# A change to a kernel

A Trainium2 kernel in raw Bass. Each change is traced through the code before it is run; then its result is given, and at the end why.

## The inputs

From the reference program:

~~~python
kernel_name = 'mk_adaln_d1_jaxref_r8_700f6c'
~~~

The reference program's inputs, by name, type and shape:

~~~text
L0_attn_hidden_states: float32 [4, 1024, 128]
L0_attn_Wqkv: float32 [384, 128]
L0_attn_bqkv: float32 [384]
L0_attn_Wd: float32 [128, 128]
L0_attn_bd: float32 [128]
L0_ffn_Wq: float32 [512, 128]
L0_ffn_keys: float32 [4, 128, 2, 64]
L0_ffn_down_embed: float32 [2048, 128]
L0_ffn_up_embed: float32 [2048, 128]
L0_ffn_Wg: float32 [512, 128]
L0_ffn_Wu: float32 [512, 128]
L0_ffn_Wd: float32 [128, 512]
L0_c: float32 [4, 128]
L0_wmod: float32 [128, 768]
~~~

## The kernel

This version passes the check below. Parts that the changes do not touch are left out, as marked.

~~~python
import concourse.bass as bass
from concourse import mybir
from contextlib import ExitStack
F32 = mybir.dt.float32
BF16 = mybir.dt.bfloat16
U32 = mybir.dt.uint32
ALU = mybir.AluOpType
ACT = mybir.ActivationFunctionType
AX = mybir.AxisListType
B, S, D = 4, 1024, 128
P = 128
NI = S // P
H, HD = 16, 8
G2 = H // 2
SCALE = HD ** -0.5
EPS = 1e-5
INTER, RH, NKEY, NEXP, TOPK = 512, 4, 128, 2048, 8
HALF = 64
NB = 32
NC = P // NB
KR = 48
SLOTS = RH * TOPK + 1
PIECE = SLOTS // 3
BIG = -1.0e30
C_ID, C_MASK, C_BONES = 0, P, 2 * P
C_COS = C_BONES + H
C_SIN = C_COS + S
C_DZ = C_SIN + S
C_IOTA = C_DZ + HD + 1
C_ALL = C_IOTA + TOPK
def constants():
# ... lines 32 to 35 left out
    row = np.arange(P)
    hh, d, g2 = row // 64, row // 8 % 8, row % 8
    c[row, C_BONES + 2 * g2 + hh] = 1.0
    t = np.arange(S, dtype=np.float32)
    cos, sin = np.cos(t), np.sin(t)
# ... lines 41 to 43 left out
    c[:, C_IOTA:C_IOTA + TOPK] = np.arange(TOPK)
    return c
def adaln_block(nc, x, wqkv, bqkv, wd, bd, wq, keys, down, up, wg, wu, wd2, cc, wmod, cst_in, out):
    ctx = ExitStack()
    with ctx:
        def sb(name, shape, dt=F32, at=ctx):
            return at.enter_context(nc.sbuf_tensor(name, shape, dt))
        def sem(name):
            return ctx.enter_context(nc.semaphore(name))
        def dram(name, shape, dt):
            return nc.dram_tensor(name, shape, dt, kind="Internal").ap()
        qs_d = dram("qs_d", [B, 2, KR, G2, S], BF16)
        ks_d = dram("ks_d", [B, 2, KR, G2, S], BF16)
        ed_d = dram("ed_d", [2, B, P, G2, 2, P], F32)
        rd_d = dram("rd_d", [B, NC, H, NB], F32)
# ... lines 59 to 68 left out
        pb = [ctx.enter_context(nc.psum_tensor(f"pb{i}", [P, 1024], F32)) for i in range(4)]
        names = (
            "w_in", "tab_in", "c_ready", "wt_ps", "wt_sb", "silu_c", "scb", "mod_ps", "mod_sb", "setup_dve", "pool_c", "bias_ps",
            "h_ready", "hT_ps", "hT_sb", "var_ready", "sd_ready", "proj", "rope", "parts", "parts_st", "prod_ready",
            "ld_ps", "ld_sb", "v_ps", "v_sb",
            "m_ld", "kd_ld", "ke_ld", "ke2_ld", "q_ld", "max_lg", "max_red", "mx_ready", "mT_done", "qm_ready", "e_lg", "exp_done",
            "av_done", "ed_masked", "ed_st", "ast_ready", "ast2_ready", "ast3_ready", "r_done", "rT_sb", "rn_ps", "r_evac",
            "rd_ready", "rdT_ps", "rdT_sb", "rd_st", "x_ld", "r_ld", "es_ready", "z_ready", "z_st",
# ... lines 77 to 83 left out
        def link(eng, ins, own, count):
            count[0] += 1
            ins.then_inc(own, 1)
            eng.wait_ge(own, count[0])
        def run(parts):
            for _ in parts:
                pass
        def wait_alone(eng, what, value, passed):
            eng.wait_ge(s[what], value)
            eng.sem_inc(s[passed], 1)
        att = ExitStack()
        km = sb("km", [P, G2, S], BF16, at=att)
        ke = sb("ke", [P, G2, S], BF16, at=att)
        kd = sb("kd", [P, G2, P], BF16, at=att)
        qa = sb("qa", [P, G2, P], BF16, at=att)
        mx = sb("mx", [P, G2, P], BF16, at=att)
        qm = sb("qm", [P, G2, P], BF16, at=att)
        mraw = sb("mraw", [P, H, 2], at=att)
        mfin = sb("mfin", [P, H], at=att)
        et = sb("et", [P, 2, 8, P], at=att)
        ast = sb("ast", [P, NI - 1, H, HD + 1], at=att)
        v_all = sb("v_all", [P, B, NI, H, HD], at=att)
        ldg = sb("ldg", [P, B, NI, H], at=att)
        identb = sb("identb", [P, P], BF16, at=att)
        maskb = sb("maskb", [P, P], BF16, at=att)
        prep = ExitStack()
        wnat = sb("wnat", [P, 24, D], at=prep)
# ... lines 111 to 147 left out
        rr = sb("rr", [P, B, H, HD], at=att)
        acur = sb("acur", [P, B, H, HD], at=att)
        att.close()
        ffn = ctx
        pr = sb("pr", [P, PIECE, D], at=ffn)
        pu = sb("pu", [P, 2, PIECE, D], at=ffn)
        h2 = sb("h2", [P, 2, B, D], at=ffn)
        h2T = sb("h2T", [P, B, P], at=ffn)
        st2 = sb("st2", [P, B, 6], at=ffn)
        mv2 = sb("mv2", [P, B, 2], at=ffn)
        sd2 = sb("sd2t", [P, B], at=ffn)
        rs2 = sb("rs2", [P, B], at=ffn)
        sg = sb("sgt", [P, 2, 512], at=ffn)
        qT = sb("qT", [P, 4, B, P], at=ffn)
        sv = sb("sv", [P, 2, B, RH, TOPK], at=ffn)
        iv = sb("iv", [P, 2, B, RH, TOPK], U32, at=ffn)
        ivf = sb("ivf", [P, 2, B * RH, TOPK], at=ffn)
        scs = sb("scs", [P, B * RH, TOPK], at=ffn)
        pos = sb("pos", [P, B * RH, TOPK], U32, at=ffn)
        pab = sb("pab", [P, 2, B * RH * TOPK], U32, at=ffn)
        pabf = sb("pabf", [P, 2, B * RH * TOPK], at=ffn)
        isel = sb("isel", [P, 2, B * RH * TOPK], at=ffn)
        ef = sb("ef", [P, B * RH * TOPK], at=ffn)
        ei = sb("ei", [P, 2, B * RH * TOPK], U32, at=ffn)
        wsub = sb("wsub", [P, B * RH, TOPK], at=ffn)
        wex = sb("wex", [P, B * RH, TOPK], at=ffn)
        wsum = sb("wsum", [P, B * RH], at=ffn)
        wrs = sb("wrs", [P, B * RH], at=ffn)
        coef = sb("coef", [P, 2, B, SLOTS], at=ffn)
        wd_s = sb("wd_s", [P, SLOTS], at=ffn)
        ws = sb("ws", [P, SLOTS], at=ffn)
        wc = sb("wc", [P, 2, SLOTS], at=ffn)
        ot = sb("ot", [P, 2, D], at=ffn)
        grid = sb("grid", [P, B * RH * TOPK * TOPK], at=ffn)
        gbuf = sb("gbuf", [P, 2, SLOTS, 2 * D], at=ffn)
        tf = sg[:, 0, :].rearrange("p (b d) -> p b d", b=B)
        ac = sg[:, 1, :].rearrange("p (b d) -> p b d", b=B)
        aT = qT[:, 0, :, :]
        hid = cst[:, C_COS:C_COS + INTER * B].rearrange("p (c b n) -> p c b n", c=4, b=B)
        allsc = grid[:, :].rearrange("p (m a c) -> p m a c", a=TOPK, c=TOPK)
        oh = grid[:, :].rearrange("p (m a) -> p m a", a=TOPK)
        def chunks_before(i):
            return 4 * sum(2 * (j + 1) for j in range(i))
        def chunk(i, b, n):
            return chunks_before(i) + b * (2 * (i + 1)) + n
        def mcount(i):
            return H * (1 if i < 4 else 2)
        def mlg(i, b, n):
            return 4 * sum(mcount(j) for j in range(i)) + b * mcount(i) + n
        def off(i, b, n):
            return 4 * sum(2 * j for j in range(i)) + b * (2 * i) + n
        def blocks(i, n):
            res = []
            for k in range(4):
                for hh in range(2):
                    g2, j = (4 * n + k, i) if n < 2 else (4 * (n % 2) + k, (n - 2) // 2)
                    res.append((hh * 4 + k, g2, hh, j))
            return res
        rT = pb[3][:, 0:512].rearrange("p (g n) -> p g n", g=4)
        rback = pb[3][:, 512:1024].rearrange("p (g q d) -> p g q d", g=4, q=4)
        solver = [pb[1 + m // 2][:, (m % 2) * 512:(m % 2) * 512 + 2 * D].rearrange("p (w h d) -> p w h d", w=2, h=H) for m in range(B)]
        px = [t[:, 0] for t in solver]
        pacc = [t[:, 1] for t in solver]
        gathered, out_st = ("gathered_even", "gathered_odd"), ("out_even", "out_odd")
        def run_units(eng, unit):
            with eng.Fori(0, NI // 2 - 1) as two:
                unit(2 * two, 0, True)
                unit(2 * two + 1, 1, True)
            unit(NI - 2, 0, True)
            unit(NI - 1, 1, False)
        block = ctx.enter_context(nc.Block())
        NSETUP_IN = [0]
        @block.sync
        def _(sp):
            w = s["w_in"]
            def ld(dst, src):
                sp.dma_start(dst, src).then_inc(w, 16)
                NSETUP_IN[0] += 1
            ld(cst[:, :], cst_in)
            ld(wnat[:, 0:3, :], wqkv.rearrange("(t p) d -> p t d", p=P))
            ld(wnat[:, 3, :], wd)
            ld(wnat[:, 4:8, :], wq.rearrange("(t p) d -> p t d", p=P))
            ld(wnat[:, 8:12, :], wg.rearrange("(t p) d -> p t d", p=P))
            ld(wnat[:, 12:16, :], wu.rearrange("(t p) d -> p t d", p=P))
            ld(wnat[:, 16:20, :], wd2.rearrange("p (t d) -> p t d", d=P))
            kn = wnat[:, 20:24, :].rearrange("k (q m) (e n) -> k q m e n", q=2, e=2)
            for h in range(RH):
                ld(kn[:, :, h // 2, h % 2, :], keys[h])
            ld(wrow[:, :], bqkv.rearrange("(a n) -> a n", a=1))
            ld(bdrow[:, :], bd.rearrange("(a n) -> a n", a=1))
            with nc.allow_non_contiguous_dma(reason="512 elements"):
                ld(cT[:, :], cc.rearrange("b k -> k b"))
# ... lines 240 to 245 left out
            with sp.Fori(0, B) as b:
                for qk, dst, order in ((0, qs_d, (0, 0, 1, 1, 0, 2)), (1, ks_d, (0, 1, 0, 1, 2, 0))):
                    sp.wait_ge(s["parts"], 2 * b + qk + 1)
                    for hh in range(2):
                        for r, part in enumerate(order):
                            sp.dma_start(dst[b, hh, r * HD:(r + 1) * HD, :, :].rearrange("d g s -> (d g) s"),
                                         qkp[64 * hh:64 * hh + 64, qk, part, :]).then_inc(s["parts_st"], 16)
            sp.wait_ge(s["parts_st"], 16 * 24 * B + 16)
            sp.wait_ge(s["pool_c"], 1)
            sp.sem_inc(s["ed_st"], 16)
            steps = [(i, b) for i in range(NI) for b in range(B)]
            def load_km(i, b):
                for hh in range(2):
                    sp.dma_start(km[64 * hh:64 * hh + KR, :, 0:(i + 1) * P], ks_d[b, hh, :, :, 0:(i + 1) * P]).then_inc(s["m_ld"], 16)
            def load_qa(i, b):
                for hh in range(2):
                    sp.dma_start(qa[64 * hh:64 * hh + KR, :, :], qs_d[b, hh, :, :, i * P:(i + 1) * P]).then_inc(s["q_ld"], 16)
            def load_kd(i, b):
                for hh in range(2):
                    sp.dma_start(kd[64 * hh:64 * hh + KR, :, :], ks_d[b, hh, :, :, i * P:(i + 1) * P]).then_inc(s["kd_ld"], 16)
            def load_ke(i, b, part):
                half = (i + 1) // 2
                j0, j1 = ((0, half), (half, i))[part]
                for hh in range(2):
                    sp.dma_start(ke[64 * hh:64 * hh + KR, :, j0 * P:j1 * P], ks_d[b, hh, :, :, j0 * P:j1 * P]
                                 ).then_inc(s[("ke_ld", "ke2_ld")[part]], 16)
            load_km(0, 0)
# ... lines 273 to 276 left out
            def start_of_step(n):
                i, b = steps[n]
                if n + 1 < len(steps):
                    sp.wait_ge(s["qm_ready"], n + 1)
                    load_qa(*steps[n + 1])
                if i > (i + 1) // 2:
                    sp.wait_ge(s["e_lg"], chunk(i, b, 0))
                    load_ke(i, b, 1)
                if n + 1 < len(steps):
                    sp.wait_ge(s["e_lg"], chunk(i, b, 1) + 1)
                    load_kd(*steps[n + 1])
            def diagonal_to_inversion(i, b):
                sp.wait_ge(s["ed_st"], 16 * (4 * i + b + 2))
                for c in range(NC):
                    sp.dma_start(xb[b * 32 + c * 8:b * 32 + c * 8 + 8, :, :, :],
                                 ed_d[i % 2, b, c * NB:(c + 1) * NB, :, :, c * NB:(c + 1) * NB].rearrange("j g e i -> g e j i")
                                 ).then_inc(s["x_ld"], 16)
            for n, (i, b) in enumerate(steps):
                after = steps[n + 1] if n + 1 < len(steps) else None
                if b or not i:
                    start_of_step(n)
                if b:
# ... lines 299 to 303 left out
                if after:
                    if after[0]:
                        sp.wait_ge(s["e_lg"], chunk(i, b, 2 + 2 * min((after[0] + 1) // 2, i) - 1) + 1)
                        load_ke(*after, 0)
                    if n + 2 < len(steps):
                        sp.wait_ge(s["mx_ready"], n + 2)
                        load_km(*steps[n + 2])
# ... lines 311 to 342 left out
        def _(g):
            nc.gpsimd.memset(ones1[:, :], 1.0).then_inc(s["c_ready"], 1)
            nc.gpsimd.memset(km[:, :, :], 1.0).then_inc(s["c_ready"], 1)
            nc.gpsimd.memset(ke[:, :, :], 1.0).then_inc(s["c_ready"], 1)
            nc.gpsimd.memset(kd[:, :, :], 1.0).then_inc(s["c_ready"], 1)
            nc.gpsimd.memset(qa[:, :, :], 0.0).then_inc(s["c_ready"], 1)
            nc.gpsimd.memset(mx[:, :, :], 0.0).then_inc(s["c_ready"], 1)
            nc.gpsimd.memset(a_all[:, :, :, :, :], 1.0).then_inc(s["c_ready"], 1)
# ... lines 351 to 356 left out
                def copy_a(b, j0, j1, done):
                    nc.gpsimd.tensor_copy(ast[:, j0:j1, :, :], a_all[:, b, j0:j1, :, :]).then_inc(s[done], 1)
                def mask(b):
                    wait_alone(g, "exp_done", chunk(i, b, 1) + 1 + 2, "passed_pool")
                    nc.gpsimd.affine_select(out=ed[:, :, :, :], in_=ed[:, :, :, :], compare_op=ALU.is_ge, fill=zero, base=0,
                                            pattern=[[0, 2], [0, G2], [1, P]], channel_multiplier=-1).then_inc(s["ed_masked"], 1)
# ... lines 363 to 384 left out
            with g.Fori(0, NI // 2) as two:
                for u in range(2):
                    i = 2 * two + u
                    wait_alone(g, "idx_ready", i + 1, "passed_pool")
                    for t in range(B):
                        wait_alone(g, "g_free", 4 * i + t + 1, "passed_pool")
                        for k in range(SLOTS - 1):
                            nc.gpsimd.indirect_dma_start(gbuf[:, t % 2, k, :], None, table,
                                                         bass.IndirectOffsetOnAxis(ei[:, u, t * 32 + k:t * 32 + k + 1], 0),
                                                         bounds_check=last_gathered, oob_is_err=False).then_inc(s[gathered[t % 2]], 16)
        @block.scalar
        def _(a):
# ... lines 397 to 404 left out
            def deviations(b):
                a.wait_ge(s["var_ready"], b + 1)
                nc.scalar.activation(sd[:, :], rs[:, :], ACT.Sqrt).then_inc(s["sd_ready"], 1)
            def turned(b):
                a.wait_ge(s["hT_ps"], b + 1)
                nc.scalar.activation(hT[:, :], pb[0][:, :], ACT.Copy).then_inc(s["hT_sb"], 1)
            def values(b, more):
                if more:
                    deviations(b + 1)
                a.wait_ge(s["v_ps"], b + 1)
                nc.scalar.activation(v_all[:, b, :, :, :].rearrange("p i h d -> p (i h d)"), pb[0][:, :], ACT.Copy).then_inc(s["v_sb"], 1)
                if more:
                    turned(b + 1)
                a.wait_ge(s["ld_ps"], b + 1)
                nc.scalar.activation(ldg[:, b, :, :].rearrange("p i h -> p (i h)"), pb[3][:, 0:NI * H], ACT.Copy).then_inc(s["ld_sb"], 1)
            deviations(0)
            turned(0)
            with a.Fori(0, B - 1) as b:
                values(b, True)
            values(B - 1, False)
            a.sem_inc(s["exp_done"], 2)
            def exps(i, b, split=False):
                step = 4 * i + b
                for n in range(2 * (i + 1)):
                    if split and n == 2 * i:
                        yield
                    a.wait_ge(s["e_lg"], chunk(i, b, n) + 1)
                    src = pb[1 + n % 2][:, :].rearrange("p (e k i) -> p e k i", e=2, k=4)
                    if n < 2:
                        if n == 0:
                            a.wait_ge(s["ed_st"], 16 * (step + 1))
                        dst = ed[:, 4 * n:4 * n + 4, :, :].rearrange("p k e i -> p e k i")
                    else:
                        a.wait_ge(s["av_done"], off(i, b, n - 2) + 1)
                        dst = et[:, n % 2, :, :].rearrange("p (e k) i -> p e k i", e=2)
# ... lines 440 to 442 left out
            def nothing(k):
                pass
            def attention_out(i, between):
                nc.scalar.activation(ac.rearrange("p b (h d) -> p b h d", d=HD), a_all[:, :, i, :, 0:HD], ACT.Copy).then_inc(s["ac_ready"], 1)
                between(0)
                a.wait_ge(s["at_ps"], i + 1)
                nc.scalar.activation(aT.rearrange("p b n -> p (b n)"), pb[0][:, 0:512], ACT.Copy).then_inc(s["at_sb"], 1)
                between(1)
                a.wait_ge(s["var2"], i + 1)
                nc.scalar.activation(sd2[:, :], rs2[:, :], ACT.Sqrt).then_inc(s["sd2"], 1)
                between(2)
                a.wait_ge(s["h2T_ps"], i + 1)
                nc.scalar.activation(h2T[:, :, :].rearrange("p b n -> p (b n)"), pb[0][:, 0:512], ACT.Copy).then_inc(s["h2T_sb"], 1)
            def gates_queries(i, between):
                for c in range(4):
                    a.wait_ge(s["gu_ps"], 4 * i + c + 1)
                    if c >= 2:
                        a.wait_ge(s["act"], 4 * i + c - 1)
                    nc.scalar.activation(sg[:, c % 2, :], pb[1 + c % 2][:, 0:512], ACT.Silu).then_inc(s["sg"], 1)
                    if c < 3:
                        between(c)
                for c in range(4):
                    a.wait_ge(s["q_ps"], 4 * i + c + 1)
                    nc.scalar.activation(qT[:, c, :, :].rearrange("p b n -> p (b n)"), pb[0][:, (c % 2) * 512:(c % 2) * 512 + 512], ACT.Copy).then_inc(s["q_sb"], 1)
            def selection(i, between):
                for k in range(3):
                    between(k)
                a.wait_ge(s["sub_ready"], i + 1)
                nc.scalar.activation(wex[:, :, :], wsub[:, :, :], ACT.Exp).then_inc(s["ex_ready"], 1)
            first = None
            for i in range(NI):
                if i:
                    run(first)
                with a.Fori(1 if i else 0, B - 1) as b:
                    run(exps(i, b))
                a.wait_ge(s["mx_ready"], 4 * (i + 1))
                nc.scalar.activation(es[:, :, :], esub[:, :, :], ACT.Exp, scale=SCALE).then_inc(s["es_ready"], 1)
                run(exps(i, B - 1))
                if i < NI - 1:
                    first = exps(i + 1, 0, True)
                    next(first)
                else:
                    attention_out(0, nothing)
                    gates_queries(0, nothing)
# ... lines 487 to 495 left out
            def unit(i, u, more):
                for t in range(B):
                    a.wait_ge(s["dots"], 4 * i + t + 1)
                    nc.scalar.activation(ws[:, :], wd_s[:, :], ACT.Silu).then_inc(s["silu_w"], 1)
                    def weigh(k):
                        if k == 0:
                            a.wait_ge(s["wc_ready"], 4 * i + t + 1)
                        a.wait_ge(s["pu_used"], 3 * (4 * i + t) + k + 1)
                        for m in range(PIECE):
                            slot = k * PIECE + m
                            last = nc.scalar.activation(pu[:, (3 * t + k) % 2, m, :], gbuf[:, t % 2, slot, D:2 * D], ACT.Copy,
                                                        scale=wc[:, t % 2, slot:slot + 1])
                        last.then_inc(s["pu_ready"], 1)
# ... lines 509 to 511 left out
                    elif more and t == 2:
                        selection(i + 1, weigh)
                    else:
                        for k in range(3):
                            weigh(k)
# ... lines 517 to 519 left out
        def _(pe):
            mm = nc.tensor.matmul
            pe.wait_ge(s["w_in"], 16 * NSETUP_IN[0])
            for n in range(6):
                if n >= 4:
                    pe.wait_ge(s["wt_sb"], n - 3)
                for t in range(4):
                    last = mm(pb[n % 4][:, t * P:(t + 1) * P], wnat[:, 4 * n + t, :], ident, start=True, stop=True)
                last.then_inc(s["wt_ps"], 1)
            pe.wait_ge(s["scb"], 1)
            pe.wait_ge(s["wt_sb"], 6)
            for b in range(B):
                mm(pb[b][:, 0:512], scb[:, b, :], wm[:, 0:512], start=True, stop=True)
                mm(pb[b][:, 512:768], scb[:, b, :], wm[:, 512:768], start=True, stop=True).then_inc(s["mod_ps"], 1)
            pe.wait_ge(s["c_ready"], 7)
            pe.wait_ge(s["setup_dve"], 1)
            pe.wait_ge(s["mod_sb"], B)
            for n in range(4):
                last = mm(pb[3][:, n:n + 1], brow[0:1, n, :], ones1[0:1, 0:1], start=True, stop=True)
            last.then_inc(s["bias_ps"], 1)
            def turn(b):
                pe.wait_ge(s["h_ready"], b + 1)
                for t in range(NI):
                    last = mm(pb[0][:, t * P:(t + 1) * P], hn[:, t, :], ident, start=True, stop=True)
                last.then_inc(s["hT_ps"], 1)
            def project(b, more):
                pe.wait_ge(s["hT_sb"], b + 1)
                for t in range(NI):
                    mm(pb[0][:, t * P:(t + 1) * P], hT[:, t * P:(t + 1) * P], wT[:, 2, :], start=True, stop=False)
                    last = mm(pb[0][:, t * P:(t + 1) * P], ones1[0:1, :], wrow[0:1, 2 * D:3 * D], start=False, stop=True)
                last.then_inc(s["v_ps"], 1)
                for qk in range(2):
                    if qk:
                        pe.wait_ge(s["rope"], 2 * b + 1)
                    for w in range(2):
                        for half in range(2):
                            last = mm(pb[1 + w][:, half * 512:(half + 1) * 512], wp[:, 2 * qk + w, :], hT[:, half * 512:(half + 1) * 512], start=True, stop=True)
                    last.then_inc(s["proj"], 1)
                pe.wait_ge(s["v_sb"], b + 1)
                if more:
                    turn(b + 1)
                pe.wait_ge(s["prod_ready"], b + 1)
                for t in range(NI):
                    last = mm(pb[3][:, t * H:(t + 1) * H], prod[:, t * P:(t + 1) * P], cst[:, C_BONES:C_BONES + H], start=True, stop=True)
                last.then_inc(s["ld_ps"], 1)
                pe.wait_ge(s["ld_sb"], b + 1)
            turn(0)
            with pe.Fori(0, B - 1) as b:
                project(b, True)
            project(B - 1, False)
            pe.sem_inc(s["av_done"], 2)
            def max_units(i, b):
                n = 0
                for h in range(H):
                    g2, hh = h // 2, h % 2
                    for c0 in range(0, (i + 1) * P, 512):
                        c1 = min(c0 + 512, (i + 1) * P)
                        if n == 0:
                            pe.wait_ge(s["m_ld"], 32 * (4 * i + b + 1))
                            pe.wait_ge(s["q_ld"], 32 * (4 * i + b + 1))
                        bank = pb[0][:, (n % 2) * 512:(n % 2) * 512 + 512]
                        if n >= 2:
                            pe.wait_ge(s["max_red"], mlg(i, b, n - 1))
                        last = mm(bank[:, 0:c1 - c0], qa[64 * hh:64 * hh + KR, g2, :], km[64 * hh:64 * hh + KR, g2, c0:c1],
                                  start=True, stop=c1 < (i + 1) * P)
                        if c1 == (i + 1) * P:
                            last = mm(bank[:, i * P - c0:i * P - c0 + P], identb[:, :], maskb[:, :], start=False, stop=True)
                        last.then_inc(s["max_lg"], 1)
                        n += 1
                        yield
            def turn_maxima(i, b):
                pe.wait_ge(s["mx_ready"], 4 * i + b + 1)
                for g2 in range(G2):
                    last = mm(pb[0][:, g2 * P:(g2 + 1) * P], mx[:, g2, :], identb[:, :], start=True, stop=True)
                last.then_inc(s["mT_done"], 1)
            def attend(i, b, after, split=False):
                step = 4 * i + b
                total = 2 * (i + 1)
                half = (i + 1) // 2
                units = max_units(*after) if after else iter(())
                todo = mcount(after[0]) if after and not split else 0
                given = [0]
                def spread(phase):
                    share = min(todo, todo * (phase + 1) // (2 * total - 2))
                    while given[0] < share:
                        next(units)
                        given[0] += 1
                started = set()
                def multiply(n):
                    if n >= 2:
                        pe.wait_ge(s["exp_done"], chunk(i, b, n) + 3)
                        if n == 2:
                            pe.wait_ge(s["ast_ready"], 4 * (i - 1) + b + 1)
                        if n == 2 + 2 * half:
                            pe.wait_ge(s["ast2_ready"], 4 * (i - 2) + b + 1)
                    elif n == 0:
                        pe.wait_ge(s["ed_masked"], step + 1)
                    for k, g2, hh, j in blocks(i, n):
                        h = 2 * g2 + hh
                        q = h % 4
                        rhs = et[:, n % 2, k, :] if n >= 2 else ed[:, g2, hh, :]
                        lhs = ast[:, j, h, :] if n >= 2 else cst[:, C_DZ:C_DZ + HD + 1]
                        last = mm(rT[32 * q:32 * q + HD + 1, h // 4, :], lhs, rhs, start=q not in started, stop=True, skip_group_check=True)
                        started.add(q)
                    return last
                pe.wait_ge(s["kd_ld"], 32 * (step + 1))
                pe.wait_ge(s["qm_ready"], step + 1)
                for n in range(total):
                    if split and n == total - 2:
                        run(units)
                        yield
                        if i > 3:
                            pe.wait_ge(s["ast3_ready"], i - 3)
                    pe.wait_ge(s["exp_done"], chunk(i, b, n) + 1)
                    if n == 2:
                        pe.wait_ge(s["ke_ld"], 32 * (4 * (i - 1) + b + 1))
                    if n == 2 + 2 * half:
                        pe.wait_ge(s["ke2_ld"], 32 * (4 * (i - 2) + b + 1))
                    for k, g2, hh, j in blocks(i, n):
                        keys_of = kd[64 * hh:64 * hh + KR + 2, g2, :] if n < 2 else ke[64 * hh:64 * hh + KR + 2, g2, j * P:(j + 1) * P]
                        last = mm(pb[1 + n % 2][:, k * P:(k + 1) * P], keys_of, qm[64 * hh:64 * hh + KR + 2, g2, :], start=True, stop=True)
                    last.then_inc(s["e_lg"], 1)
                    spread(2 * n)
# ... lines 643 to 655 left out
                for g4 in range(4):
                    last = mm(pb[3][:, 512 + g4 * P:512 + (g4 + 1) * P], rts[:, g4, :], ident, start=True, stop=True)
                last.then_inc(s["rn_ps"], 1)
            run(max_units(0, 0))
            turn_maxima(0, 0)
            def nothing(k):
                pass
            def attention_out(i, u, between):
                pe.wait_ge(s["ac_ready"], i + 1)
                for t in range(B):
                    last = mm(pb[0][:, t * P:(t + 1) * P], ac[:, t, :], ident, start=True, stop=True)
                last.then_inc(s["at_ps"], 1)
                between(0)
                pe.wait_ge(s["at_sb"], i + 1)
                for t in range(B):
                    mm(pb[0][:, 512 + t * P:512 + (t + 1) * P], aT[:, t, :], wT[:, 3, :], start=True, stop=False)
                    last = mm(pb[0][:, 512 + t * P:512 + (t + 1) * P], ones1[0:1, :], bdrow[0:1, :], start=False, stop=True)
                last.then_inc(s["y_ps"], 1)
                between(1)
                pe.wait_ge(s["h2_ready"], i + 1)
                for t in range(B):
                    last = mm(pb[0][:, t * P:(t + 1) * P], h2[:, u, t, :], ident, start=True, stop=True)
                last.then_inc(s["h2T_ps"], 1)
                between(2)
            def gates_queries(i, u, between):
                pe.wait_ge(s["h2T_sb"], i + 1)
                hx = h2T[:, :, :].rearrange("p b n -> p (b n)")
                for c in range(4):
                    if c >= 2:
                        pe.wait_ge(s["act"], 4 * i + c - 1)
                    mm(pb[1 + c % 2][:, 0:512], wT[:, 8 + c, :], hx, start=True, stop=True)
                    mm(pb[1 + c % 2][:, 512:1024], wT[:, 12 + c, :], hx, start=True, stop=True).then_inc(s["gu_ps"], 1)
                    if c:
                        between(c - 1)
                for c in range(4):
                    if c >= 2:
                        pe.wait_ge(s["q_sb"], 4 * i + c - 1)
                    mm(pb[0][:, (c % 2) * 512:(c % 2) * 512 + 512], wT[:, 4 + c, :], hx, start=True, stop=True).then_inc(s["q_ps"], 1)
            def selection(i, u, between):
                pe.wait_ge(s["act"], 4 * i + 4)
                pe.wait_ge(s["q_sb"], 4 * i + 4)
                for t in range(B):
                    if t >= 2:
                        pe.wait_ge(s["sim_red"], 4 * i + t - 1)
                    for q in range(2):
                        for h in range(RH):
                            c, e = 2 * q + h // 2, h % 2
                            last = mm(pb[1 + t % 2][:, e * 512 + c * P:e * 512 + (c + 1) * P], qT[64 * e:64 * e + 64, c, t, :],
                                      wT[64 * e:64 * e + 64, 20 + c, :], start=True, stop=True)
                    last.then_inc(s["sim_ps"], 1)
                    if t:
                        between(t - 1)
                for t in range(B):
                    for c in range(4):
                        last = mm(pb[0][:, t * P:(t + 1) * P], hid[:, c, t, :], wT[:, 16 + c, :], start=c == 0, stop=c == 3)
                last.then_inc(s["mlp_ps"], 1)
            first = None
            for i in range(NI):
                if i:
                    run(first)
                with pe.Fori(1 if i else 0, B - 1) as b:
                    run(attend(i, b, (i, b + 1)))
                run(attend(i, B - 1, (i + 1, 0) if i < NI - 1 else None))
                pe.wait_ge(s["rd_ready"], i + 1)
                mm(pb[1][0:B * H, 0:P], rdn[:, :, :].rearrange("p b h -> p (b h)"), ident, start=True, stop=True).then_inc(s["rdT_ps"], 1)
                pe.wait_ge(s["rdT_sb"], i + 1)
                if i < NI - 1:
                    first = attend(i + 1, 0, (i + 1, 1), True)
                    next(first)
                    pe.wait_ge(s["exp_done"], chunk(i + 1, 0, 2 * (i + 1) - 1) + 3)
                else:
                    attention_out(0, 0, nothing)
                    gates_queries(0, 0, nothing)
# ... lines 729 to 731 left out
                for c in range(NC):
                    rows = slice(c * NB, (c + 1) * NB)
                    for m in range(B):
                        wait_alone(pe, "rr_ready", 16 * i + 4 * c + m + 1, "passed_pe")
                        for h in range(H):
                            last = mm(px[m][rows, h, :], vtb[rows, m, h, :], rr[rows, m, h, :], start=True, stop=True, skip_group_check=True)
                        last.then_inc(s["px_done"], 1)
                    if c < NC - 1:
                        for m in range(B):
                            wait_alone(pe, "acur", 16 * i + 4 * c + m + 1, "passed_pe")
                            for h in range(H):
                                for to in range(c + 1, NC):
                                    last = mm(pacc[m][to * NB:(to + 1) * NB, h, :], edb[rows, m, h, to * NB:(to + 1) * NB],
                                              acur[rows, m, h, :], start=(c == 0 and h == 0), stop=True, skip_group_check=True)
                            last.then_inc(s["acc_done"], 1)
                pe.wait_ge(s["acur"], 16 * (i + 1))
            pe.sem_inc(s["pu_used"], 2)
            def unit(i, u, more):
                for t in range(B):
                    def add_up(k):
                        pe.wait_ge(s["pu_ready"], 3 * (4 * i + t) + k + 1)
                        if k == 2:
                            pe.sem_inc(s["g_free"], 1)
                        for m in range(PIECE):
                            last = mm(pb[3][:, (t % 2) * 512:(t % 2) * 512 + D], ident, pu[:, (3 * t + k) % 2, m, :],
                                      start=k == 0 and m == 0, stop=k == 2 and m == PIECE - 1)
                        last.then_inc(s["pu_used"], 1)
# ... lines 759 to 761 left out
                    elif more and t == 1:
                        selection(i + 1, 1 - u, add_up)
                    else:
                        for k in range(3):
                            add_up(k)
            run_units(pe, unit)
        @block.vector
        def _(v):
            V = nc.vector
            n = [0]
            def lk(ins):
                link(v, ins, s["dve"], n)
            def restart():
                v.sem_clear(s["dve"])
                n[0] = 0
            v.wait_ge(s["w_in"], 16 * NSETUP_IN[0])
            v.wait_ge(s["c_ready"], 7)
            V.tensor_copy(identb[:, :], ident)
            lk(V.tensor_copy(maskb[:, :], cst[:, C_MASK:C_MASK + P]))
            v.wait_ge(s["wt_sb"], 1)
            for qk in range(2):
                src = wT[:, qk, :].rearrange("p (g e d) -> p e d g", g=G2, e=2)
                bsrc = wrow[0:1, qk * D:(qk + 1) * D].rearrange("p (g e d) -> p e d g", g=G2, e=2)
                for w in range(2):
                    dst = wp[:, 2 * qk + w, :].rearrange("p (e d g) -> p e d g", e=2, g=G2)
                    bdst = brow[0:1, 2 * qk + w, :].rearrange("p (e d g) -> p e d g", e=2, g=G2)
                    for dd, ss in ((dst, src), (bdst, bsrc)):
                        for e in range(2):
                            if w == 0:
                                lk(V.tensor_copy(dd[:, e], ss[:, e]))
                            else:
                                lk(V.tensor_copy(dd[:, e, 2:8], ss[:, e, 2:8]))
                                lk(V.tensor_copy(dd[:, e, 0], ss[:, e, 1]))
# ... lines 795 to 801 left out
            for m in (2, 5):
                lk(V.tensor_scalar(tmpm[:, :, :], mod[:, :, m, :], -1.0, 0.25, ALU.mult, ALU.max))
                lk(V.tensor_tensor(tmpm[:, :, :], tmpm[:, :, :], mod[:, :, m, :], ALU.max))
                lk(V.tensor_scalar(mod[:, :, m, :], mod[:, :, m, :], 0.0, 2.0, ALU.is_ge, ALU.mult))
                lk(V.tensor_scalar(mod[:, :, m, :], mod[:, :, m, :], -1.0, None, ALU.add))
# ... lines 807 to 817 left out
                v.wait_ge(s["dve"], n[0])
                V.tensor_scalar(rs[:, :], mv[:, :, 1], EPS, None, ALU.add).then_inc(s["var_ready"], 1)
                v.wait_ge(s["sd_ready"], b + 1)
                lk(V.reciprocal(rs[:, :], sd[:, :]))
                if later:
                    v.wait_ge(s["hT_ps"], b)
                for t in range(NI):
                    V.tensor_scalar(hn[:, t, :], xs[:, b, t, :], mv[:, t, 0:1], rs[:, t:t + 1], ALU.subtract, ALU.mult).then_inc(s["dve"], 1)
                n[0] += NI
                v.wait_ge(s["dve"], n[0])
                lk(V.tensor_tensor(hn[:, :, :], hn[:, :, :], mod[:, b, 1:2, :].broadcast_to([P, NI, D]), ALU.mult))
                V.tensor_tensor(hn[:, :, :], hn[:, :, :], mod[:, b, 0:1, :].broadcast_to([P, NI, D]), ALU.add).then_inc(s["h_ready"], 1)
            def rotate_split(b, more):
                restart()
                if more:
                    normalise(b + 1)
                for qk, res in ((0, qf), (1, kf)):
                    v.wait_ge(s["proj"], 2 * b + qk + 1)
                    V.scalar_tensor_tensor(t1[:, :], pb[1][:, :], bcol[:, 2 * qk:2 * qk + 1], cst[:, C_COS:C_COS + S], ALU.add, ALU.mult).then_inc(s["dve"], 1)
                    V.scalar_tensor_tensor(t2[:, :], pb[2][:, :], bcol[:, 2 * qk + 1:2 * qk + 2], cst[:, C_SIN:C_SIN + S], ALU.add, ALU.mult).then_inc(s["dve"], 1)
                    n[0] += 2
                    v.wait_ge(s["dve"], n[0])
                    lk(V.tensor_tensor(res[:, :], t1[:, :], t2[:, :], ALU.add))
                    v.sem_inc(s["rope"], 1)
                    if qk == 0:
                        v.wait_ge(s["parts_st"], 16 * 24 * b + 16)
                    lk(V.tensor_copy(qkp[:, qk, 0, :], res[:, :]))
                    lk(V.tensor_tensor(t1[:, :], res[:, :], qkp[:, qk, 0, :], ALU.subtract))
                    lk(V.tensor_copy(qkp[:, qk, 1, :], t1[:, :]))
                    V.tensor_tensor(qkp[:, qk, 2, :], t1[:, :], qkp[:, qk, 1, :], ALU.subtract).then_inc(s["parts"], 1)
                    v.wait_ge(s["parts"], 2 * b + qk + 1)
                V.tensor_tensor(prod[:, :], qf[:, :], kf[:, :], ALU.mult).then_inc(s["prod_ready"], 1)
                v.wait_ge(s["prod_ready"], b + 1)
            restart()
            normalise(0, False)
            with v.Fori(0, B - 1) as b:
                rotate_split(b, True)
            rotate_split(B - 1, False)
            v.wait_ge(s["parts_st"], 16 * 24 * B + 16)
            v.sem_inc(s["a_ready"], 1)
            mrow = mx[:, :, :].rearrange("p g (e c) -> p g e c", e=2)
            restart()
            v.wait_ge(s["ld_sb"], B)
            lk(V.memset(pb[3][:, 0:512], 0.0))
            def maxima(i, b):
                k = 0
                nch = 1 if i < 4 else 2
                for h in range(H):
                    for c in range(nch):
                        w = min(512, (i + 1) * P - 512 * c)
                        v.wait_ge(s["max_lg"], mlg(i, b, k) + 1)
                        V.reduce_max(mraw[:, h, c:c + 1], pb[0][:, (k % 2) * 512:(k % 2) * 512 + w], AX.X).then_inc(s["max_red"], 1)
                        k += 1
                v.wait_ge(s["max_red"], mlg(i, b, k))
                if nch == 2:
                    lk(V.tensor_tensor(mfin[:, :], mraw[:, :, 0], mraw[:, :, 1], ALU.max))
                else:
                    lk(V.tensor_copy(mfin[:, :], mraw[:, :, 0]))
                mf = mfin[:, :].rearrange("p (g e) -> p g e", e=2)
                lk(V.tensor_scalar(mrow[:, :, :, KR], mf, -1.0, None, ALU.mult))
                lk(V.scalar_tensor_tensor(mrow[:, :, :, KR + 1], mf, -1.0, mrow[:, :, :, KR], ALU.mult, ALU.subtract))
                eb = esub[:, b, :].rearrange("p (g e) -> p g e", e=2)
                lb = ldg[:, b, i, :].rearrange("p (g e) -> p g e", e=2)
                if i:
                    v.wait_ge(s["es_ready"], i)
                lk(V.tensor_tensor(eb, lb, mrow[:, :, :, KR], ALU.add))
                V.tensor_tensor(eb, eb, mrow[:, :, :, KR + 1], ALU.add).then_inc(s["mx_ready"], 1)
            def shifted_queries(i, b):
                v.wait_ge(s["mT_done"], 4 * i + b + 1)
                V.tensor_tensor(qm[:, :, :].rearrange("p g n -> p (g n)"), qa[:, :, :].rearrange("p g n -> p (g n)"), pb[0][:, :], ALU.add).then_inc(s["qm_ready"], 1)
            def turn_back(i, b):
                v.wait_ge(s["rn_ps"], 4 * i + b + 1)
                V.tensor_copy(rsb[:, b, :, :].rearrange("p (g q) d -> p g q d", g=4), rback[:, :, :, 0:HD + 1]).then_inc(s["r_evac"], 1)
            def attend_dve(i, b, after):
                restart()
                if after:
                    maxima(*after)
                    shifted_queries(*after)
                turn_back(i, b)
            def attention_out(i, u):
                v.wait_ge(s["y_ps"], i + 1)
                lk(V.tensor_tensor(tf, pb[0][:, 512:1024].rearrange("p (b d) -> p b d", b=B), mod[:, :, 2, :], ALU.mult))
                lk(V.tensor_tensor(xs[:, :, i, :], xs[:, :, i, :], tf, ALU.add))
                for t in range(B):
                    V.bn_stats(st2[:, t, :], xs[:, t, i, :]).then_inc(s["dve"], 1)
                n[0] += B
                v.wait_ge(s["dve"], n[0])
                for t in range(B):
                    V.bn_aggr(mv2[:, t, :], st2[:, t, :]).then_inc(s["dve"], 1)
                n[0] += B
                v.wait_ge(s["dve"], n[0])
                V.tensor_scalar(rs2[:, :], mv2[:, :, 1], EPS, None, ALU.add).then_inc(s["var2"], 1)
                v.wait_ge(s["sd2"], i + 1)
                lk(V.reciprocal(rs2[:, :], sd2[:, :]))
                for t in range(B):
                    V.tensor_scalar(h2[:, u, t, :], xs[:, t, i, :], mv2[:, t, 0:1], rs2[:, t:t + 1], ALU.subtract, ALU.mult).then_inc(s["dve"], 1)
                n[0] += B
                v.wait_ge(s["dve"], n[0])
                lk(V.tensor_tensor(h2[:, u, :, :], h2[:, u, :, :], mod[:, :, 4, :], ALU.mult))
                V.tensor_tensor(h2[:, u, :, :], h2[:, u, :, :], mod[:, :, 3, :], ALU.add).then_inc(s["h2_ready"], 1)
            def gates(i, u):
                for c in range(4):
                    v.wait_ge(s["sg"], 4 * i + c + 1)
                    V.tensor_tensor(hid[:, c, :, :].rearrange("p b n -> p (b n)"), sg[:, c % 2, :], pb[1 + c % 2][:, 512:1024], ALU.mult).then_inc(s["act"], 1)
            def best_keys(i, u):
                for t in range(B):
                    wait_alone(v, "sim_ps", 4 * i + t + 1, "passed_dve")
                    for q in range(2):
                        for h in range(RH):
                            c, e = 2 * q + h // 2, h % 2
                            V.max(sv[:, q, t, h, :], pb[1 + t % 2][:, e * 512 + c * P:e * 512 + (c + 1) * P]).then_inc(s["dve"], 1)
                    n[0] += 8
                    v.wait_ge(s["dve"], n[0])
# ... lines 931 to 936 left out
            def selection(i, u):
                TH = B * RH
# ... lines 939 to 942 left out
                for m in range(TH):
                    V.max(scs[:, m, :], allsc[:, m].rearrange("p a c -> p (a c)")).then_inc(s["dve"], 1)
                n[0] += TH
                v.wait_ge(s["dve"], n[0])
# ... lines 947 to 950 left out
                V.tensor_tensor(wsub[:, :, :], scs[:, :, :], scs[:, :, 0:1].broadcast_to([P, TH, TOPK]), ALU.subtract).then_inc(s["sub_ready"], 1)
                yield
                pf = pos[:, :, :].rearrange("p m k -> p (m k)")
                lk(V.tensor_scalar(pab[:, 0, :], pf, 3, None, ALU.logical_shift_right))
                lk(V.tensor_scalar(pab[:, 1, :], pf, 7, None, ALU.bitwise_and))
                lk(V.tensor_copy(pabf[:, :, :], pab[:, :, :]))
                for q in range(2):
# ... lines 958 to 960 left out
                    lk(V.tensor_tensor(o4, o4, ivf[:, q].unsqueeze(2).broadcast_to([P, TH, TOPK, TOPK]), ALU.mult))
                    lk(V.reduce_sum(isel[:, q, :], oh, AX.X))
                    yield
                lk(V.scalar_tensor_tensor(ef[:, :], isel[:, 0, :], float(NKEY), isel[:, 1, :], ALU.mult, ALU.add))
                lk(V.tensor_scalar(ef[:, :], ef[:, :], float(NEXP - 1), None, ALU.min))
                V.tensor_copy(ei[:, u, :], ef[:, :]).then_inc(s["idx_ready"], 1)
                v.wait_ge(s["mlp_ps"], i + 1)
                lk(V.tensor_tensor(tf, pb[0][:, 0:512].rearrange("p (b d) -> p b d", b=B), mod[:, :, 5, :], ALU.mult))
                lk(V.tensor_tensor(xs[:, :, i, :], xs[:, :, i, :], tf, ALU.add))
                v.wait_ge(s["ex_ready"], i + 1)
                lk(V.reduce_sum(wsum[:, :], wex[:, :, :], AX.X))
                lk(V.reciprocal(wrs[:, :], wsum[:, :]))
                lk(V.tensor_tensor(wex[:, :, :], wex[:, :, :], wrs[:, :].unsqueeze(2).broadcast_to([P, TH, TOPK]), ALU.mult))
                wf = wex[:, :, :].rearrange("p (t h) k -> p t (h k)", t=B)
                lk(V.scalar_tensor_tensor(coef[:, u, :, 0:SLOTS - 1], ef[:, :].rearrange("p (t m) -> p t m", t=B), NEXP - 1.5, wf, ALU.is_lt, ALU.mult))
                lk(V.tensor_tensor(wf, wf, coef[:, u, :, 0:SLOTS - 1], ALU.subtract))
                lk(V.reduce_sum(coef[:, u, :, SLOTS - 1:SLOTS], wf, AX.X))
            maxima(0, 0)
            shifted_queries(0, 0)
            for i in range(NI):
                if i:
                    shifted_queries(i, 1)
                    turn_back(i, 0)
                with v.Fori(1 if i else 0, B - 1) as b:
                    attend_dve(i, b, (i, b + 1))
                attend_dve(i, B - 1, (i + 1, 0) if i < NI - 1 else None)
                restart()
                v.wait_ge(s["r_evac"], 4 * (i + 1))
# ... lines 989 to 1021 left out
                if i < NI - 1:
                    maxima(i + 1, 1)
                else:
                    gates(0, 0)
                    best_keys(0, 0)
                    left = selection(0, 0)
                for c in range(NC):
                    rows = slice(c * NB, (c + 1) * NB)
                    for b in range(B):
                        if c == 0:
                            V.tensor_copy(rr[rows, b, :, :], rn[rows, b, :, :]).then_inc(s["rr_ready"], 1)
                        else:
                            v.wait_ge(s["acc_done"], 12 * i + 4 * (c - 1) + b + 1)
                            lk(V.tensor_tensor(rr[rows, b, :, :], pacc[b][rows, :, :], rdn[rows, b, :].unsqueeze(2).broadcast_to([NB, H, HD]), ALU.mult))
# ... lines 1036 to 1043 left out
            def finish(i, t):
                v.wait_ge(s["pu_used"], 3 * (4 * i + t) + 5)
                v.wait_ge(s[out_st[t % 2]], 16 * (2 * i + t // 2 + 1))
                lk(V.tensor_tensor(ot[:, t % 2, :], pb[3][:, (t % 2) * 512:(t % 2) * 512 + D], mod[:, t, 5, :], ALU.mult))
                V.tensor_tensor(ot[:, t % 2, :], ot[:, t % 2, :], xs[:, t, i, :], ALU.add).then_inc(s["out_ready"], 1)
# ... lines 1049 to 1075 left out
def kernel(**inputs):
# ... lines 1077 to 1084 left out
    args = [nc.dram_tensor(n, a.shape, mybir.dt.from_np(a.dtype), kind="ExternalInput").ap() for n, a in arrays.items()]
    args.append(nc.dram_tensor("out", (B, S, D), F32, kind="ExternalOutput").ap())
# ... lines 1087 to 1090 left out
~~~

## The check

Each version is built for the chip and then run in the instruction-level simulator with its race detector on. The run must end, and the outputs must be finite and agree with the reference within bounds. A version can fail by a data race, a semaphore race, a deadlock, NaN or inf, wrong values, a read of memory that it has not written, or a refusal by the build. The simulator fills memory that was never written with NaN and refuses most reads of bytes that still belong to an earlier tile.

## Change 1, to the kernel above

~~~diff
--- before.py
+++ after.py
@@ -190,8 +190,11 @@
             return 4 * sum(2 * (j + 1) for j in range(i))
         def chunk(i, b, n):
             return chunks_before(i) + b * (2 * (i + 1)) + n
+        def max_parts(i):
+            together = max(1, 512 // ((i + 1) * P))
+            return [(h, together, c0) for h in range(0, H, together) for c0 in range(0, (i + 1) * P, 512)]
         def mcount(i):
-            return H * (1 if i < 4 else 2)
+            return len(max_parts(i))
         def mlg(i, b, n):
             return 4 * sum(mcount(j) for j in range(i)) + b * mcount(i) + n
         def off(i, b, n):
@@ -569,24 +572,23 @@
             project(B - 1, False)
             pe.sem_inc(s["av_done"], 2)
             def max_units(i, b):
-                n = 0
-                for h in range(H):
-                    g2, hh = h // 2, h % 2
-                    for c0 in range(0, (i + 1) * P, 512):
-                        c1 = min(c0 + 512, (i + 1) * P)
-                        if n == 0:
-                            pe.wait_ge(s["m_ld"], 32 * (4 * i + b + 1))
-                            pe.wait_ge(s["q_ld"], 32 * (4 * i + b + 1))
-                        bank = pb[0][:, (n % 2) * 512:(n % 2) * 512 + 512]
-                        if n >= 2:
-                            pe.wait_ge(s["max_red"], mlg(i, b, n - 1))
-                        last = mm(bank[:, 0:c1 - c0], qa[64 * hh:64 * hh + KR, g2, :], km[64 * hh:64 * hh + KR, g2, c0:c1],
-                                  start=True, stop=c1 < (i + 1) * P)
-                        if c1 == (i + 1) * P:
-                            last = mm(bank[:, i * P - c0:i * P - c0 + P], identb[:, :], maskb[:, :], start=False, stop=True)
-                        last.then_inc(s["max_lg"], 1)
-                        n += 1
-                        yield
+                for n, (h0, together, c0) in enumerate(max_parts(i)):
+                    w = min(512, (i + 1) * P - c0)
+                    if n == 0:
+                        pe.wait_ge(s["m_ld"], 32 * (4 * i + b + 1))
+                        pe.wait_ge(s["q_ld"], 32 * (4 * i + b + 1))
+                    if n >= 2:
+                        pe.wait_ge(s["max_red"], mlg(i, b, n - 1))
+                    for h in range(h0, h0 + together):
+                        g2, hh = h // 2, h % 2
+                        place = pb[0][:, (n % 2) * 512 + (h - h0) * w:(n % 2) * 512 + (h - h0 + 1) * w]
+                        last_block = c0 + w == (i + 1) * P
+                        last = mm(place, qa[64 * hh:64 * hh + KR, g2, :], km[64 * hh:64 * hh + KR, g2, c0:c0 + w],
+                                  start=True, stop=not last_block)
+                        if last_block:
+                            last = mm(place[:, w - P:w], identb[:, :], maskb[:, :], start=False, stop=True)
+                    last.then_inc(s["max_lg"], 1)
+                    yield
             def turn_maxima(i, b):
                 pe.wait_ge(s["mx_ready"], 4 * i + b + 1)
                 for g2 in range(G2):
@@ -860,15 +862,13 @@
             v.wait_ge(s["ld_sb"], B)
             lk(V.memset(pb[3][:, 0:512], 0.0))
             def maxima(i, b):
-                k = 0
                 nch = 1 if i < 4 else 2
-                for h in range(H):
-                    for c in range(nch):
-                        w = min(512, (i + 1) * P - 512 * c)
-                        v.wait_ge(s["max_lg"], mlg(i, b, k) + 1)
-                        V.reduce_max(mraw[:, h, c:c + 1], pb[0][:, (k % 2) * 512:(k % 2) * 512 + w], AX.X).then_inc(s["max_red"], 1)
-                        k += 1
-                v.wait_ge(s["max_red"], mlg(i, b, k))
+                for k, (h0, together, c0) in enumerate(max_parts(i)):
+                    w = min(512, (i + 1) * P - c0)
+                    v.wait_ge(s["max_lg"], mlg(i, b, k) + 1)
+                    V.reduce_max(mraw[:, h0:h0 + together, c0 // 512], pb[0][:, (k % 2) * 512:(k % 2) * 512 + together * w].rearrange("p (h n) -> p h n", n=w),
+                                 AX.X).then_inc(s["max_red"], 1)
+                v.wait_ge(s["max_red"], mlg(i, b, mcount(i)))
                 if nch == 2:
                     lk(V.tensor_tensor(mfin[:, :], mraw[:, :, 0], mraw[:, :, 1], ALU.max))
                 else:
~~~

### Trace

1. Hunks in order.
 - Helpers: new `max_parts(i)` lists `(h, together, c0)`; `mcount(i)` becomes its length. `mlg` and `spread` inherit the new counts, and with them the values of `max_lg` and `max_red`.
 - `max_units` (TensorE): up to four heads now share one 512-column half of `pb[0]`; one `max_lg` increment per part.
 - `maxima` (VectorE): one `reduce_max` per part, over a `[P, together, w]` view of PSUM into a strided `mraw` column; the final `max_red` wait uses `mcount(i)`.

2. Shapes of the parts.
 - i=0: `512 // 128` = 4, heads 0, 4, 8, 12, c0=0, so 4 parts.
 - i=1: 512 // 256 = 2, giving 8 parts.
 - i=2 (512 // 384) and i=3 (512 // 512): together 1, 16 parts.
 - i=4..7: the quotient is 0, `max(1, 0)` gives 1, and c0 takes 0 and 512, giving 32 parts.

 All of 4, 2 and 1 divide H=16, so `h0 + together` never passes 16. From i=2 on the counts equal the old ones (16 or 32). Width: 4·128 = 512, 2·256 = 512, 384, 512; for i=4 the two widths are 512 and 128. No part exceeds 512 fp32, which is one 2 KiB bank, so the `(n % 2) * 512` start keeps each part in one of the two banks of `pb[0]`.

3. Do producer and consumer count alike? Per step, TensorE increments `max_lg` once per part, and VectorE waits `mlg(i, b, k) + 1`. For (0,0): `mlg` = 0, waits 1, 2, 3, 4. For (0,1) the base is 4, waits 5..8. For (1,0) the base is 4·4 = 16, waits 17..24; the increments before it number 4·4 = 16. For (2,0) the base is 16+32 = 48; for (7,3) it is 4·(4+8+16+16+32+32+32)+96 = 656, and its last wait is 688. `max_red` is incremented once per part as well, so `mlg(i, b, mcount(i))` is exactly the number reached by the step's last reduction. Within the `Fori` over b only b is symbolic; `mcount(i)` is a Python integer.

4. Does a bank get overwritten before it is reduced? Part n>=2 waits `max_red >= mlg(i, b, n - 1)`, that is base + n - 1 reductions, which includes reduction n-2, the last user of bank n%2. For (0,0), n=2 waits 1 and n=3 waits 2. VectorE meanwhile reads the other bank, so there is no collision from this pair. Parts 0 and 1 of the next step have no such wait, but `attend` opens with `pe.wait_ge(s["qm_ready"], step + 1)`, and `shifted_queries` increments that after reading all of `pb[0]`. The initial `max_units(0, 0)` follows the projection waits on `v_sb` and `ld_sb`. Closed by those lines.

5. Can `spread` run the generator dry, or leave parts unissued? `todo = mcount(after[0])` is the number of yields. At i=0, after=(0,1): total=2, the divisor is 2, todo=4: phase 0 gives 2, phase 1 gives 4. At after=(1,0): todo=8, shares 4 and 8. At i=1: divisor 6, todo=8: phases give 1, 2, 4, 5, 6, 8. `min(todo, ...)` caps the calls, so `next` never passes the last yield. The phase at which all are given is 2·total−3 whatever todo is. The rest of `attend` is left out in part; `spread(2 * n)` with n = total−1 has phase 2·total−2, which already gives all. In the split form todo is 0 and `run(units)` issues everything.

6. Does anything cyclic arise? The split step for i=1 makes TensorE issue the 8 parts of (1,1) before it yields, with part 2 waiting on the first reduction. VectorE runs `maxima(i + 1, 1)` at the matching place, ahead of the solver loop that needs TensorE. In ordinary steps `attend_dve` runs `maxima(*after)` before `turn_back`. Between parts and reductions, each part from n=2 on needs only the reduction two before it, and each reduction only its own part; the `m_ld` and `q_ld` waits of part 0 are as before. No cycle.

7. Several accumulation groups in one bank: does a `start=True` for head 1 damage head 0? The Trainium skill's PSUM page says that a starting matmul clears the written bits of the whole 2 KiB bank, not the data. For i=0 the sequence is head 0 into columns 0:128 with start, mask onto 0:128 without start, then head 1 into 128:256 with start. The mask of each head follows its own product directly, so its bits are set when the mask adds. Clearing them afterwards harms nothing, since no later matmul accumulates there. Finite, intact sums result.

8. Row tiles: even heads contract rows 0..47 and odd heads rows 64..111, and for i=0 and 1 they now write one bank without a semaphore between them. The skill's PSUM page warns that writes from different row tiles into one bank can collide when they run at the same time. Are two such products adjacent? together > 1 happens only for i<=1, where c0=0 and w=(i+1)·P, so `last_block` is true for every head. Hence a mask product with `identb`, contracting all 128 rows, stands between each even and odd product. It occupies every row group, so it cannot run beside either neighbour as an independent row tile, and the skill's TensorE page has matmuls start and complete in program order. The pattern row-half then full array into one bank already exists in the old unit; the new one is full array then row-half. For i>=2 each part holds one head, and heads meeting in a bank are separated by `max_red`. The hazard is not triggered, though this is the access that most depends on the mask product.

9. Mask placement. `place[:, w - P:w]`: i=0 gives 0:128; i=2 gives 256:384; i=5, c0=512, w=256 gives 128:256, matching the old `i * P - c0` = 128. For i=4, c0=0: 512 is not 640, so no mask and stop=True, as before. Key columns `c0:c0 + w` stay inside the loaded `(i + 1) * P`.

10. The reduction operands. Output `mraw[:, h0:h0 + together, c0 // 512]` is [P, together], step 2 fp32, in SBUF; input is one PSUM tensor [P, together, w], innermost axis reduced. `reduce_sum(isel[:, q, :], oh, AX.X)` shows the 3-D to 2-D form in use. The column is 0 for i<4 and 0 or 1 later, so `mraw[:, :, 0]` and `[:, :, 1]` are all written before `mfin` reads them: the `max_red` wait stands between. The previous reads of `mraw` end in `lk`, which waits before the next `maxima`.

11. DMA side: `load_km(*steps[n + 2])` waits `mx_ready`, which still follows the last reduction of the step that used `km`; none of the printed loaders uses `max_lg` or `max_red`.

12. Weighing: counts, banks, flags and shapes all agree. The riskiest new access is an odd head's product into the bank just written by an even head's; the full-height `identb` product between them closes it. The forecast is that the version passes, with a small remainder for stricter checking of row tiles.

Verdict before the run: it passes the check (chance of passing: 88 in 100).

### Result

The version failed with a data race.

~~~text
PsumBankConflict: PSUM bank conflict (core 0): PE WRITE(pb0) and the earlier PE WRITE(pb0) both use PSUM bank 0, partitions 0-31, and nothing orders them: the earlier instruction is PE instruction #197 and engine PE is only synchronized with PE instructions through #196. PSUM collision: two Tensor Engine matmuls from different row tiles (stationary operands at SBUF partitions 0 and 64, tiling mode 64x128) write the same PSUM bank quadrant (partitions 0-127 and 0-127) without ordering. The PE array runs different row tiles of one tiling mode concurrently; on trn2 this is NRT error 1004 (PSUM_COLLISION) at 4 or more fp32 columns per matmul and silently wrong sums at 1-2 columns.
Prior Instruction I-4198 :  PE Matmult wait:S[q_ld]>=32 out=[dt.float32@pb0_set:[[1024, 128], [1, 128]]] in=[dt.bfloat16@km_set:[[8192, 48], [1, 128]], dt.bfloat16@qa_set:[[1024, 48], [1, 128]]] start_tensor_calc=True stop_tensor_calc=False tile_size=(64, 128) tile_position=(0, 0) 
Current Instruction I-4200 :  PE Matmult out=[dt.float32@pb0_set+128:[[1024, 128], [1, 128]]] in=[dt.bfloat16@km_set+524288:[[8192, 48], [1, 128]], dt.bfloat16@qa_set+65536:[[1024, 48], [1, 128]]] start_tensor_calc=True stop_tensor_calc=False tile_size=(64, 128) tile_position=(64, 0) 
~~~

## Trying a fix

Prior I-4198 (PE #197) is head 0's product of `max_units(0, 0)`: it waits for `q_ld` 32, sits at `tile_position=(0, 0)` and fills columns 0:128. Current I-4200 is head 1's: `km` and `qa` start at partition 64, position (64, 0), output `pb0_set+128`. Both lie in bank 0, and PE is synchronized only through #196. `for h in range(h0, h0 + together)` set this off by putting both parities into one half of `pb[0]`. The mask product between them runs in another mode and is no completion wait, contrary to step 8. For i=1, heads 0 and 1 share a bank likewise. A repair must keep each part in one row tile, so that `max_red` separates the parities. Grouping equal `hh` does that with the counts kept; `maxima` must follow the same order.

~~~diff
--- before.py
+++ after.py
@@ -193,5 +193,5 @@
         def max_parts(i):
             together = max(1, 512 // ((i + 1) * P))
-            return [(h, together, c0) for h in range(0, H, together) for c0 in range(0, (i + 1) * P, 512)]
+            return [(g0, hh, together, c0) for g0 in range(0, G2, together) for hh in range(2) for c0 in range(0, (i + 1) * P, 512)]
         def mcount(i):
             return len(max_parts(i))
@@ -573,5 +573,5 @@
             pe.sem_inc(s["av_done"], 2)
             def max_units(i, b):
-                for n, (h0, together, c0) in enumerate(max_parts(i)):
+                for n, (g0, hh, together, c0) in enumerate(max_parts(i)):
                     w = min(512, (i + 1) * P - c0)
                     if n == 0:
@@ -580,7 +580,7 @@
                     if n >= 2:
                         pe.wait_ge(s["max_red"], mlg(i, b, n - 1))
-                    for h in range(h0, h0 + together):
-                        g2, hh = h // 2, h % 2
-                        place = pb[0][:, (n % 2) * 512 + (h - h0) * w:(n % 2) * 512 + (h - h0 + 1) * w]
+                    for m in range(together):
+                        g2 = g0 + m
+                        place = pb[0][:, (n % 2) * 512 + m * w:(n % 2) * 512 + (m + 1) * w]
                         last_block = c0 + w == (i + 1) * P
                         last = mm(place, qa[64 * hh:64 * hh + KR, g2, :], km[64 * hh:64 * hh + KR, g2, c0:c0 + w],
@@ -864,8 +864,9 @@
             def maxima(i, b):
                 nch = 1 if i < 4 else 2
-                for k, (h0, together, c0) in enumerate(max_parts(i)):
+                mparts = mraw[:, :, :].rearrange("p (g e) c -> p g e c", e=2)
+                for k, (g0, hh, together, c0) in enumerate(max_parts(i)):
                     w = min(512, (i + 1) * P - c0)
                     v.wait_ge(s["max_lg"], mlg(i, b, k) + 1)
-                    V.reduce_max(mraw[:, h0:h0 + together, c0 // 512], pb[0][:, (k % 2) * 512:(k % 2) * 512 + together * w].rearrange("p (h n) -> p h n", n=w),
+                    V.reduce_max(mparts[:, g0:g0 + together, hh, c0 // 512], pb[0][:, (k % 2) * 512:(k % 2) * 512 + together * w].rearrange("p (h n) -> p h n", n=w),
                                  AX.X).then_inc(s["max_red"], 1)
                 v.wait_ge(s["max_red"], mlg(i, b, mcount(i)))
~~~

Every part now uses one `hh`, so its products share a row tile, and a bank changes parity only after a `max_red` wait or between steps after `qm_ready`. The counts stay 4, 8, 16 and 32, and `mparts` puts each maximum at head 2·g+hh. The new risk is the strided `reduce_max` output; the remaining one is a fault that the early stop hid, such as the mask product followed by another row-tile product. Both weigh little. Chance of passing: 90 in 100.

The patched version passed the check.

The pass confirms that one row tile per part satisfies the checker and that the regrouped maxima keep the values in bounds; the patched version was not run on a chip. It cures the fault with no added wait, and keeps the packing and part counts. The cause's "so that `max_red` separates the parities" is false for `i` below 4: there `n % 2` equals `hh`, so each parity has its own bank. Nor must a repair keep each part in one row tile: by the rule, a semaphore wait for the even head's product before the odd head's would order the two writes as well.

## Why change 1 failed

The rule is in the message and on the PSUM page of the Trainium skill: software must order writes from different row tiles of one tiling mode to one bank and quadrant. Before the change each part held one head. For `i` < 4 the parities used different banks; for larger `i` they met in one only past `pe.wait_ge(s["max_red"], mlg(i, b, n - 1))` or, between steps, after `qm_ready`. No chip run of a pair with a full-height product between is shown here, so harm on a chip is unclear.

The trace in hindsight. Step 8 found the exact pair and dismissed it: "It occupies every row group, so it cannot run beside either neighbour as an independent row tile". That the interposed `identb` product orders head 0 before head 1 was assumed, and the message does not accept it. The program order that step 8 takes from the TensorE page does not fill the gap: the same page shows row tiles overlapping with starts about 4 ns apart, and the PSUM page leaves row-tile writes to software synchronization.

The printed code held the evidence: `qa[64 * hh:...]` changes row tile with parity, the new `place` keeps both heads in one half of `pb[0]`, and the waits come per part. For `i` = 0 and 1 the removed lines had stepped `n` for every head, which supplied the bank change. Step 12's closing line falls with step 8. The part counts in steps 2 to 5 hold, and the patched version leaves them as they are.

To carry over. When matmuls of one tiling mode whose operands start at different partitions (0 and 64 here) are packed into the same quadrant of one PSUM bank, look for a semaphore wait or an explicit drain between the two row tiles, or give each row tile its own bank. Do not accept an intervening full-height matmul as the order unless a source says so.
